# Graph edge aggregation with normalisation, node selection and a routed feed-forward layer

A Trainium2 kernel in raw Bass, and a series of changes to it. Each change is traced through the code, then its result is given.

The kernel loads and transposes the edge lists in `prepare`, then walks them in `edge_sums` over `Q` steps of `SUPERS` groups, with the first `EARLY + 1` steps unrolled and the rest in a `Fori`. A value `flag` chooses between a path that loads 128-row windows of `x` and a general path that gathers rows. The Pool engine adds message rows into four DRAM tables by accumulating transfers: `place` picks the table and its add count, `table_added` orders adds to one table, and `table_cleared` orders the first add after the nine zeroing transfers of that table. `combine` sums the tables, multiplies by `W`, normalises and stores the rows, `choose` finds the kept nodes by a radix search, and `ffn` gathers them and adds its result into the output. Within each block, engines are ordered by explicit semaphores.

## The inputs

The reference program's inputs, by name, type and shape:

~~~text
x: float32 [12500, 256]
src: int32 [212500]
dst: int32 [212500]
edge_weight: float32 [212500]
L0_gnn_W: float32 [256, 256]
L0_gnn_bias: float32 [256]
L0_ffn_attention_mask: float32 [8, 1, 1, 512]
L0_ffn_wr: float32 [256, 1]
L0_ffn_br: float32 [1]
L0_ffn_w1: float32 [256, 1024]
L0_ffn_b1: float32 [1024]
L0_ffn_w2: float32 [1024, 256]
L0_ffn_b2: float32 [256]
~~~

## The kernel

This version passes the check below. Parts that the changes do not touch are left out, as marked.

~~~python
from contextlib import ExitStack
import concourse.bass as bass
from concourse import mybir
P = 128
F32 = mybir.dt.float32
F32R = mybir.dt.float32r
BF16 = mybir.dt.bfloat16
I32 = mybir.dt.int32
ALU = mybir.AluOpType
ACT = mybir.ActivationFunctionType
AX = mybir.AxisListType
EPS = 1e-5
TABLES = 4
EARLY = 1
CLEAR_ROWS = 11
EDGES_PER_SUPER = 1024
CH = EDGES_PER_SUPER // P
SUPERS = 2
BATCH = 4
TG = 4
WEIGHTS = 8
NFIELD = 5
SRC, REL, WGT, SPARE, DST = range(NFIELD)
PAIRS = ((0, 0), (0, 1), (1, 0))
def is_zero(value):
    return isinstance(value, int) and value == 0
class Steps:
    def __init__(self, engine, sem):
        self.engine, self.sem, self.base, self.k = engine, sem, 0, 0
    def rebase(self, base):
        self.base, self.k = base, 0
    def wait(self, instruction):
        instruction.then_inc(self.sem, 1)
        self.k += 1
        self.engine.wait_ge(self.sem, self.base + self.k)
def wait_if(engine, sem, value):
    if not isinstance(value, int) or value > 0:
        engine.wait_ge(sem, value)
def build_constants(nc, k, sem):
    g = nc.gpsimd
# ... lines 41 to 55 left out
    st.wait(g.memset(k["eps"][:], EPS))
    st.wait(g.memset(k["zero"][:], 0.0))
    return st.k
def build(nc, x, src, dst, wgt, W, bias, wr, br, w1, b1, w2, b2, out):
    N, D = x.shape
    E = src.shape[0]
    H = w1.shape[1]
    KD, KH = D // P, H // P
    NT = -(-N // P)
    LAST = N - (NT - 1) * P
    GROUPS = NT // TG
    TAIL = NT - GROUPS * TG
    S = -(-E // EDGES_PER_SUPER)
    S += S % SUPERS
    Q = S // SUPERS
    OVER = S * EDGES_PER_SUPER - E
    BATCHES = SUPERS * CH // BATCH
    NCH = SUPERS * CH
    KEPT = max(1, int(0.5 * N)) - 1
    SLOTS = -(-KEPT // P)
    SG = SLOTS // TG
    STAIL = SLOTS - SG * TG
    assert Q <= P and OVER < EDGES_PER_SUPER and GROUPS % 2 == 0 and TAIL and SG % 2 == 0 and STAIL == 1
    CLEARS = -(-(N + P) // (P * CLEAR_ROWS))
    ROWS = CLEARS * P * CLEAR_ROWS
    assert ROWS >= N + P and ROWS >= NT * P
    xn_dram = nc.dram_tensor("xn_rows", [NT * P, D], F32, kind="Internal").ap()
    tables = [nc.dram_tensor(f"aggregate{i}", [ROWS, D], F32, kind="Internal").ap() for i in range(TABLES)]
    def tile_rows(a, g, tiles=TG):
        return a[bass.ds(g * (TG * P), tiles * P), :].rearrange("(t p) d -> p t d", p=P)
    with ExitStack() as whole:
        def sb(ctx, name, shape, dt=F32):
            return ctx.enter_context(nc.sbuf_tensor(name, shape, dt))
        def sem(name):
            return whole.enter_context(nc.semaphore(name))
        consts = {
            "ident": sb(whole, "ident", [P, P]),
            "lower": sb(whole, "lower", [P, P]),
# ... lines 94 to 98 left out
        }
        ident, lower, before, ones = (consts[n] for n in ("ident", "lower", "before", "ones"))
        row, col = consts["row"], consts["col"]
        w1_parts = sb(whole, "w1_parts", [P, 2, KD, H], F32R)
        w2_parts = sb(whole, "w2_parts", [P, 2, KH, D], F32R)
# ... lines 104 to 110 left out
        weights_loaded = sem("weights_loaded")
        table_cleared = [sem(f"table_cleared{i}") for i in range(TABLES)]
        table_added = [sem(f"table_added{i}") for i in range(TABLES)]
        CONSTS = 11
        held = sem("held")
        def hold(engine):
            engine.sem_inc(held, 1)
        eps = consts["eps"]
        with ExitStack() as edge_ctx:
            consts["zero"] = sb(edge_ctx, "zero", [P, CLEAR_ROWS * D])
            edges = sb(edge_ctx, "edges", [P, Q + 1, SUPERS, NFIELD, CH])
            window_row = sb(edge_ctx, "window_row", [1, Q + 1, SUPERS], I32)
            flag = sb(edge_ctx, "flag", [1, 1], I32)
            prepare(nc, locals())
            edge_sums(nc, locals())
        with ExitStack() as late:
            kept_row = sb(late, "kept_row", [P, (SG + 2) * TG], I32)
            base_stored = sem("base_stored")
            with ExitStack() as middle:
                base = sb(middle, "base", [P, NT, D])
                wts = sb(middle, "wts", [P, NT])
                combine(nc, locals())
                choose(nc, locals())
            ffn(nc, locals())
def clear(sp, v, t, z):
    rows = P * CLEAR_ROWS
    sp.dma_start(v["tables"][t][z * rows:(z + 1) * rows, :].rearrange("(p r) d -> p (r d)", r=CLEAR_ROWS),
                 v["consts"]["zero"][:]).then_inc(v["table_cleared"][t], 16)
def prepare(nc, v):
    (src, dst, wgt, consts, edges, window_row, flag, tables, table_cleared, sem, sb) = (
        v[n] for n in "src dst wgt consts edges window_row flag tables table_cleared sem sb".split())
    N, D, Q, OVER, KD = (v[n] for n in "N D Q OVER KD".split())
    ident, zero, col = consts["ident"], consts["zero"], consts["col"]
    consts_ready, weights_loaded = v["consts_ready"], v["weights_loaded"]
    E1 = EDGES_PER_SUPER
    with ExitStack() as c:
        src_i = sb(c, "src_i", [Q, SUPERS, E1], I32)
        dst_i = sb(c, "dst_i", [Q, SUPERS, E1], I32)
        lists = [sb(c, n, [Q, SUPERS, E1]) for n in ("src_f", "rel_f", "wgt_f", "dst_f")]
        src_f, rel_f, wgt_f, dst_f = lists
        fields = (SRC, REL, WGT, DST)
        lo = sb(c, "lo", [Q, SUPERS])
        hi = sb(c, "hi", [Q, SUPERS])
        spread = sb(c, "spread", [Q, SUPERS])
        first = sb(c, "first", [Q, SUPERS])
        wide = sb(c, "wide", [Q, SUPERS])
        wide_row = sb(c, "wide_row", [1, SUPERS, Q])
        any_wide = sb(c, "any_wide", [1, 1])
        spare = sb(c, "spare", [P, 1])
        w1_sb = sb(c, "w1_sb", [P, KD, v["H"]])
        w2_sb = sb(c, "w2_sb", [P, v["KH"], D])
        BANKS = 4
        turn_ps = [c.enter_context(nc.psum_tensor(f"turn_ps{i}", [P, 4, P], F32)) for i in range(BANKS)]
# ... lines 164 to 171 left out
        meta_read = sem("meta_read")
        split_step = sem("split_step")
        dve_step = sem("prepare_dve_step")
        NTURN = len(lists) * SUPERS * (CH // 4)
        LIST_DMAS = 4
        block = c.enter_context(nc.Block())
        @block.gpsimd
        def _(pool):
            n = build_constants(nc, consts, consts_ready)
            assert n == v["CONSTS"]
            pool.wait_ge(weights_loaded, 16 * WEIGHTS)
            for n, (w, parts) in enumerate(((w1_sb, v["w1_parts"]), (w2_sb, v["w2_parts"]))):
                nc.gpsimd.tensor_copy(parts[:, 0, :, :], w[:]).then_inc(split_step, 1)
                pool.wait_ge(split_step, n + 1)
                nc.gpsimd.tensor_tensor(parts[:, 1, :, :], w[:], parts[:, 0, :, :].bitcast(F32), ALU.subtract)
        @block.sync
        def _(sp):
            for a, t, loaded in ((dst, dst_i, dst_loaded), (src, src_i, src_loaded), (wgt, wgt_f, wgt_loaded)):
                sp.dma_start(t[0:1, 0, :], a[0:E1].rearrange("(o e) -> o e", o=1)).then_inc(loaded, 16)
                sp.dma_start(t[0:1, 1, :], a[E1 - OVER:2 * E1 - OVER].rearrange("(o e) -> o e", o=1)).then_inc(loaded, 16)
                for q0, q1 in ((1, 8), (8, Q)):
                    sp.dma_start(t[q0:q1, :, :], a[q0 * SUPERS * E1 - OVER:q1 * SUPERS * E1 - OVER]
                                 .rearrange("(q g e) -> q g e", g=SUPERS, e=E1)).then_inc(loaded, 16)
            sp.wait_ge(consts_ready, v["CONSTS"])
            for t in range(TABLES // 2):
                for z in range(v["CLEARS"]):
                    clear(sp, v, t, z)
        @block.scalar
        def _(act):
            for a, t in ((v["w1"].rearrange("(k p) n -> p k n", p=P), w1_sb),
                         (v["w2"].rearrange("(k p) n -> p k n", p=P), w2_sb),
                         (v["W"].rearrange("(k p) n -> p k n", p=P), v["W_sb"]),
                         (v["b2"].partition_broadcast(P), v["b2_sb"]),
                         (v["wr"].rearrange("n o -> (n o)").partition_broadcast(P), v["wr_sb"]),
                         (v["br"].partition_broadcast(P), v["br_sb"]),
                         (v["bias"].partition_broadcast(P), v["bias_sb"])):
                act.dma_start(t[:], a).then_inc(weights_loaded, 16)
            with nc.allow_non_contiguous_dma(reason="the bias of the first product, once"):
                act.dma_start(v["b1_sb"][:], v["b1"].rearrange("(c p) -> p c", p=P)).then_inc(weights_loaded, 16)
            for n in range(NTURN):
                f, g, half = n // (SUPERS * 2), n // 2 % SUPERS, n % 2
                act.wait_ge(turned, n + 1)
                act.activation(edges[:, 0:Q, g, fields[f], 4 * half:4 * half + 4],
                               turn_ps[n % BANKS][:, :, 0:Q].rearrange("p k q -> p q k"), ACT.Copy).then_inc(turn_copied, 1)
        @block.vector
        def _(dve):
            st = Steps(dve, dve_step)
            vec = nc.vector
            vec.memset(edges[:, Q, :, :, :], 0.0)
            vec.memset(window_row[0:1, Q:Q + 1, :], 0)
            dve.wait_ge(dst_loaded, 16 * LIST_DMAS)
            st.wait(vec.tensor_copy(dst_f[:], dst_i[:]))
            vec.tensor_reduce(lo[:], dst_f[:], op=ALU.min, axis=AX.X)
            st.wait(vec.tensor_reduce(hi[:], dst_f[:], op=ALU.max, axis=AX.X))
            st.wait(vec.tensor_scalar(first[:], lo[:], float(N - P), None, ALU.min))
            st.wait(vec.tensor_tensor(spread[:], hi[:], first[:], ALU.subtract))
            vec.tensor_scalar(wide[:], spread[:], float(P), None, ALU.is_ge).then_inc(lists_ready, 1)
            for g in range(SUPERS):
                last = vec.tensor_scalar(rel_f[:, g, :], dst_f[:, g, :], first[:, g:g + 1], None, ALU.subtract)
            last.then_inc(rel_ready, 1)
            dve.wait_ge(src_loaded, 16 * LIST_DMAS)
            vec.tensor_copy(src_f[:], src_i[:]).then_inc(rel_ready, 1)
            dve.wait_ge(wgt_loaded, 16 * LIST_DMAS)
            vec.memset(wgt_f[0:1, 0, E1 - OVER:E1], 0.0).then_inc(rel_ready, 1)
            dve.wait_ge(meta_turned, 1)
            vec.tensor_copy(window_row[0:1, 0:Q, :].rearrange("o q g -> o g q"), turn_ps[0][0:1, 0:SUPERS, 0:Q])
            vec.tensor_copy(wide_row[:], turn_ps[1][0:1, 0:SUPERS, 0:Q]).then_inc(meta_read, 1)
            dve.wait_ge(meta_read, 1)
            st.wait(vec.tensor_reduce(any_wide[:], wide_row[:].rearrange("o g q -> o (g q)"), op=ALU.max, axis=AX.X))
            vec.tensor_copy(flag[:], any_wide[:])
            dve.wait_ge(consts_ready, v["CONSTS"])
            st.wait(vec.tensor_scalar(spare[:], col[:], float(N), None, ALU.add))
            dve.wait_ge(turn_copied, NTURN)
            for g in range(SUPERS):
                vec.tensor_scalar(edges[:, 0:Q, g, SPARE, :], edges[:, 0:Q, g, SRC, :], -1.0, spare[:], ALU.mult, ALU.add)
        @block.tensor
        def _(pe):
            t = nc.tensor
            pe.wait_ge(consts_ready, v["CONSTS"])
            pe.wait_ge(lists_ready, 1)
            for g in range(SUPERS):
                t.transpose(turn_ps[0][0:1, g, 0:Q], first[:, g:g + 1], ident[0:Q, 0:Q])
                last = t.transpose(turn_ps[1][0:1, g, 0:Q], wide[:, g:g + 1], ident[0:Q, 0:Q])
            last.then_inc(meta_turned, 1)
            pe.wait_ge(rel_ready, 3)
            pe.wait_ge(meta_read, 1)
            for n in range(NTURN):
                f, g, half = n // (SUPERS * 2), n // 2 % SUPERS, n % 2
                wait_if(pe, turn_copied, n + 1 - BANKS)
                for k in range(4):
                    e0 = (4 * half + k) * P
                    last = t.transpose(turn_ps[n % BANKS][:, k, 0:Q], lists[f][:, g, e0:e0 + P], ident[0:Q, 0:Q])
                last.then_inc(turned, 1)
def edge_sums(nc, v):
    hold = v['hold']
    (x, consts, edges, window_row, flag, tables, table_cleared, table_added, sem, sb) = (
        v[n] for n in "x consts edges window_row flag tables table_cleared table_added sem sb".split())
    N, D, Q, NCH, BATCHES, ROWS = (v[n] for n in "N D Q NCH BATCHES ROWS".split())
    ident, lower, row = consts["ident"], consts["lower"], consts["row"]
    PER_SUPER = CH // BATCH
    with ExitStack() as c:
        def ps(name, shape):
            return c.enter_context(nc.psum_tensor(name, shape, F32))
# ... lines 275 to 285 left out
        std = sb(c, "std", [P, BATCH])
        gathered = sb(c, "gathered", [P, SUPERS, CH, D])
        target = sb(c, "target", [P, SUPERS, CH], I32)
        put_row = sb(c, "put_row", [P, NCH], I32)
        msg = sb(c, "msg", [P, 2 * BATCH, D])
        src_ps = [ps(f"src_ps{i}", [P, BATCH, P]) for i in range(2)]
        mix_ps = [ps(f"mix_ps{i}", [P, BATCH, P]) for i in range(2)]
        msg_ps = [ps(f"msg_ps{i}", [P, 2, D]) for i in range(4)]
        cur_ready = sem("cur_ready")
        src_turned = sem("src_turned")
        picked = sem("picked")
        rows_ready = sem("rows_ready")
        mix_done = sem("mix_done")
        mix_copied = sem("mix_copied")
        msg_done = sem("msg_done")
        msg_copied = sem("msg_copied")
        window_loaded = [sem(f"window_loaded{i}") for i in range(SUPERS)]
        target_ready = sem("target_ready")
        window_ready = sem("window_ready")
        mv_ready = sem("mv_ready")
        std_ready = sem("std_ready")
        rows_gathered = [sem(f"rows_gathered{i}") for i in range(SUPERS)]
        edge_step = sem("edge_dve_step")
        block = c.enter_context(nc.Block())
        def steps(engine, body, first=0):
            for q in range(first, EARLY + 1):
                body(q)
            with engine.Fori(EARLY + 1, Q) as q:
                body(q)
        def place(t, j):
            if isinstance(t, int) and t < EARLY * BATCHES:
                return j % (TABLES // 2), 2 * t + j // (TABLES // 2)
            return j, t + (EARLY * BATCHES if j < TABLES // 2 else -EARLY * BATCHES)
        def wait_added(engine, t, j):
            table, adds = place(t, j)
            engine.wait_ge(table_added[table], 16 * (adds + 1))
        def vector_body(dve, general):
            vec = nc.vector
            st = Steps(dve, edge_step)
            def window_stats(q, g):
                dve.wait_ge(window_loaded[g], 16 * (q + 1))
                return vec.bn_stats(stats[:, 0, :], raw[:, g, :])
            def window_norm(q, g):
                wait_if(dve, msg_done, 2 * PER_SUPER * (SUPERS * q + g - 1))
                vec.tensor_scalar(window[:, g, :], raw[:, g, :], mv[:, 0, 0:1], std[:, 0:1],
                                  ALU.subtract, ALU.mult).then_inc(window_ready, 1)
            def norm_gathered(q, g, hb):
                t = PER_SUPER * (SUPERS * q + g) + hb
                if hb == 0:
                    dve.wait_ge(rows_gathered[g], 16 * CH * (q + 1))
                rows = gathered[:, g, hb * BATCH:(hb + 1) * BATCH, :]
                for k in range(BATCH):
                    last = vec.bn_stats(stats[:, k, :], rows[:, k, :])
                st.wait(last)
                hold(dve)
# ... lines 341 to 345 left out
                for k in range(BATCH):
                    last = vec.tensor_scalar(rows[:, k, :], rows[:, k, :], mv[:, k, 0:1], std[:, k:k + 1],
                                             ALU.subtract, ALU.mult)
                last.then_inc(window_ready, 1)
            def body(q):
                for g in range(SUPERS):
                    dve.wait_ge(cur_ready, SUPERS * q + g + 1)
# ... lines 353 to 402 left out
            if not general:
                st.wait(window_stats(0, 0))
                vec.bn_aggr(mv[:, 0, :], stats[:, 0, :]).then_inc(mv_ready, 1)
            first = st.k
            for q in range(EARLY + 1):
                body(q)
                assert st.k == first + (q + 1) * a_step
            with dve.Fori(EARLY + 1, Q) as q:
                st.rebase(first + q * a_step)
                body(q)
        @block.vector
        def _(dve):
            wide = dve.value_load(flag[0:1, 0:1], min_val=0, max_val=1)
            with dve.If(wide):
                vector_body(dve, True)
            with dve.Else():
                vector_body(dve, False)
        def tensor_body(pe, general):
# ... lines 421 to 436 left out
            def message(t, q, bt):
# ... lines 438 to 444 left out
                for half in range(2):
# ... lines 446 to 452 left out
                    last.then_inc(msg_done, 1)
            def body(q):
                first = is_zero(q)
                for bt in range(BATCHES):
                    t = BATCHES * q + bt
                    sources(q, bt)
                    if general:
                        if not (first and bt < 1):
                            message(t - 1, q if bt >= 1 else q - 1, (bt - 1) % BATCHES)
                        continue
                    if not (first and bt < 1):
                        mix(t - 1, (bt - 1) % BATCHES)
                    if not (first and bt < 2):
                        message(t - 2, q if bt >= 2 else q - 1, (bt - 2) % BATCHES)
            steps(pe, body)
            end = BATCHES * Q
            if general:
                message(end - 1, Q - 1, BATCHES - 1)
            else:
                mix(end - 1, BATCHES - 1)
                message(end - 2, Q - 1, BATCHES - 2)
                message(end - 1, Q - 1, BATCHES - 1)
        @block.tensor
        def _(pe):
            wide = pe.value_load(flag[0:1, 0:1], min_val=0, max_val=1)
            with pe.If(wide):
                tensor_body(pe, True)
            with pe.Else():
                tensor_body(pe, False)
        def scalar_body(act, general):
# ... lines 483 to 500 left out
            def root(n, k):
                act.wait_ge(mv_ready, n + 1)
                act.activation(std[:, 0:k], mv[:, 0:k, 1], ACT.Sqrt, bias=v["eps"][:]).then_inc(std_ready, 1)
            def body(q):
                first = is_zero(q)
                for bt in range(BATCHES):
                    t = BATCHES * q + bt
                    if bt % PER_SUPER == 0:
                        next_fields(q, bt // PER_SUPER)
                    if general:
                        root(t, BATCH)
                        msg_copy(t, q, bt)
                        continue
                    if bt % PER_SUPER == 1:
                        root(SUPERS * q + bt // PER_SUPER + 1, 1)
                    mix_copy(t, bt)
                    if not (first and bt < 1):
                        msg_copy(t - 1, q, (bt - 1) % BATCHES)
            act.activation(cur[:, 0, :, :], edges[:, 0, 0, :, :], ACT.Copy).then_inc(cur_ready, 1)
            if not general:
                root(0, 1)
            steps(act, body)
            if not general:
                msg_copy(BATCHES * Q - 1, Q - 1, BATCHES - 1)
        @block.scalar
        def _(act):
            wide = act.value_load(flag[0:1, 0:1], min_val=0, max_val=1)
            with act.If(wide):
                scalar_body(act, True)
            with act.Else():
                scalar_body(act, False)
        @block.sync
        def _(sp):
            CLEARS = v["CLEARS"]
            def clear_rest(first, end):
                for z in range(first, end):
                    for t in range(TABLES // 2, TABLES):
                        wait_if(sp, table_cleared[t], 16 * z)
                        clear(sp, v, t, z)
            wide = sp.value_load(flag[0:1, 0:1], min_val=0, max_val=1)
            with sp.If(wide):
                clear_rest(0, CLEARS)
            with sp.Else():
                def load_window(q, g):
                    wait_if(sp, window_ready, SUPERS * (q - 1) + g + 1)
                    r0 = sp.value_load(window_row[0:1, bass.ds(q, 1), g], min_val=0, max_val=N - P)
                    sp.dma_start(raw[:, g, :], x[bass.ds(r0, P), :]).then_inc(window_loaded[g], 16)
                def body(q):
                    load_window(q, 1)
                    load_window(q + 1, 0)
                load_window(0, 0)
                body(0)
                clear_rest(0, CLEARS // 2)
                load_window(1, 1)
                clear_rest(CLEARS // 2, CLEARS)
                load_window(2, 0)
                steps(sp, body, 2)
        def add_to_table(pool, q, bt):
            t = BATCHES * q + bt
            pool.wait_ge(rows_ready, t + 1)
            for j in range(BATCH):
                if j % 2 == 0:
                    pool.wait_ge(msg_copied, 2 * t + j // 2 + 1)
                table, adds = place(t, j)
                if is_zero(adds):
                    pool.wait_ge(table_cleared[table], 16 * v["CLEARS"])
                wait_if(pool, table_added[table], 16 * adds)
                slot = bt * BATCH + j
                hold(pool)
                pool.indirect_dma_start(
                    out=tables[table], out_offset=bass.IndirectOffsetOnAxis(ap=put_row[:, slot:slot + 1], axis=0),
                    in_=msg[:, (bt % 2) * BATCH + j, :], in_offset=None,
                    compute_op=ALU.add).then_inc(table_added[table], 16)
        def gather_rows(pool, q, g):
            pool.wait_ge(target_ready, SUPERS * q + g + 1)
            wait_if(pool, msg_done, 2 * PER_SUPER * (SUPERS * (q - 1) + g + 1))
            for k in range(CH):
                hold(pool)
                pool.indirect_dma_start(
                    out=gathered[:, g, k, :], out_offset=None, in_=x,
                    in_offset=bass.IndirectOffsetOnAxis(ap=target[:, g, k:k + 1], axis=0)).then_inc(rows_gathered[g], 16)
        @block.gpsimd
        def _(pool):
            wide = pool.value_load(flag[0:1, 0:1], min_val=0, max_val=1)
            with pool.If(wide):
                def general_body(q):
                    for g in range(SUPERS):
                        gather_rows(pool, q, g)
                        for hb in range(PER_SUPER):
                            if g == 0 and not is_zero(q):
                                add_to_table(pool, q - 1, (SUPERS - 1) * PER_SUPER + hb)
                            elif g > 0:
                                add_to_table(pool, q, (g - 1) * PER_SUPER + hb)
                steps(pool, general_body)
                for hb in range(PER_SUPER):
                    add_to_table(pool, Q - 1, (SUPERS - 1) * PER_SUPER + hb)
            with pool.Else():
                def body(q):
                    for bt in range(BATCHES):
                        add_to_table(pool, q, bt)
                steps(pool, body)
            for j in range(BATCH):
                wait_added(pool, (Q - 1) * BATCHES + BATCHES - 1, j)
def combine(nc, v):
    hold = v['hold']
    (x, xn_dram, tables, sem, sb, base, wts, wr_sb, br_sb, bias_sb, tile_rows) = (
        v[n] for n in "x xn_dram tables sem sb base wts wr_sb br_sb bias_sb tile_rows".split())
    N, D, GROUPS, TAIL, LAST, NT, KD, W_sb = (v[n] for n in "N D GROUPS TAIL LAST NT KD W_sb".split())
    ident = v["consts"]["ident"]
    with ExitStack() as c:
        parts = sb(c, "parts", [P, 2, TABLES, TG, D])
        xb = sb(c, "xb", [P, 2, TG, D])
        x1 = sb(c, "x1", [P, 2, TG, D])
# ... lines 614 to 620 left out
        aggT_ps = [c.enter_context(nc.psum_tensor(f"aggT_ps{i}", [P, KD, TG * P], F32)) for i in range(2)]
        sum_ps = [c.enter_context(nc.psum_tensor(f"sum_ps{i}", [P, TG, D], F32)) for i in range(2)]
# ... lines 623 to 628 left out
        PAIRS_OF_GROUPS = GROUPS // 2
# ... lines 630 to 640 left out
        @block.sync
        def _(sp):
            def load_parts(i, b, tiles=TG):
                wait_if(sp, sums_turned, 2 * i + b - 1)
                for j in range(TABLES):
                    sp.dma_start(parts[:, b, j, 0:tiles, :], tile_rows(tables[j], 2 * i + b, tiles)).then_inc(parts_loaded[b], 16)
            def load_x(i, b, tiles=TG):
                wait_if(sp, x1_ready, 2 * i + b - 1)
                if tiles == TG:
                    sp.dma_start(xb[:, b, :, :], tile_rows(x, 2 * i + b)).then_inc(x_loaded[b], 16)
                else:
                    n0 = GROUPS * TG * P
                    sp.dma_start(xb[:, b, 0:tiles - 1, :], x[n0:n0 + (tiles - 1) * P, :]
                                 .rearrange("(t p) d -> p t d", p=P)).then_inc(x_loaded[b], 16)
                    sp.dma_start(xb[0:LAST, b, tiles - 1, :], x[N - LAST:N, :]).then_inc(x_loaded[b], 16)
            def body(i):
                load_parts(i + 1, 0)
                load_x(i, 1)
                load_parts(i + 1, 1)
                load_x(i + 1, 0)
            load_parts(0, 0)
            load_x(0, 0)
            load_parts(0, 1)
            body(0)
            with sp.Fori(1, PAIRS_OF_GROUPS - 1) as i:
                body(i)
            load_parts(PAIRS_OF_GROUPS, 0, TAIL)
            load_x(PAIRS_OF_GROUPS - 1, 1)
            load_x(PAIRS_OF_GROUPS, 0, TAIL)
        @block.tensor
        def _(pe):
            def turn_sums(i, b, tiles=TG):
                g = 2 * i + b
                pe.wait_ge(sums_ready, g + 1)
                wait_if(pe, aggT_copied, g - 1)
                for t in range(tiles):
                    for k in range(KD):
                        last = nc.tensor.transpose(aggT_ps[b][:, k, t * P:(t + 1) * P], parts[:, b, 0, t, k * P:(k + 1) * P],
                                                   ident[:])
                last.then_inc(sums_turned, 1)
            def product(i, b, tiles=TG):
                g = 2 * i + b
                pe.wait_ge(aggT_copied, g + 1)
                wait_if(pe, x1_ready, g - 1)
                for t in range(tiles):
                    for k in range(KD):
                        last = nc.tensor.matmul(sum_ps[b][:, t, :], lhsT=aggT[:, b, k, t * P:(t + 1) * P], rhs=W_sb[:, k, :],
                                                start=(k == 0), stop=(k == KD - 1))
                last.then_inc(product_done, 1)
            turn_sums(0, 0)
            turn_sums(0, 1)
            product(0, 0)
            with pe.Fori(1, GROUPS // 2) as i:
                turn_sums(i, 0)
                product(i - 1, 1)
                turn_sums(i, 1)
                product(i, 0)
            turn_sums(GROUPS // 2, 0, TAIL)
            product(GROUPS // 2 - 1, 1)
            product(GROUPS // 2, 0, TAIL)
        @block.scalar
        def _(act):
            def root(i, b, tiles=TG):
                act.wait_ge(mv_ready, 2 * i + b + 1)
                act.activation(std[:, b, 0:tiles], mv[:, b, 0:tiles, 1], ACT.Sqrt, bias=v["eps"][:]).then_inc(std_ready, 1)
            def store(i, b, tiles=TG):
                act.wait_ge(xn_ready, 2 * i + b + 1)
                act.dma_start(tile_rows(xn_dram, 2 * i + b, tiles), xn[:, b, 0:tiles, :]).then_inc(xn_stored[b], 16)
            def aggT_copy(i, b, tiles=TG):
                g = 2 * i + b
                act.wait_ge(sums_turned, g + 1)
                wait_if(act, product_done, g - 1)
                act.activation(aggT[:, b, :, 0:tiles * P], aggT_ps[b][:, :, 0:tiles * P], ACT.Copy).then_inc(aggT_copied, 1)
            def body(i):
                aggT_copy(i, 1)
                root(i, 0)
                if not isinstance(i, int):
                    store(i - 1, 1)
                aggT_copy(i + 1, 0)
                root(i, 1)
                store(i, 0)
            aggT_copy(0, 0)
            body(0)
            with act.Fori(1, PAIRS_OF_GROUPS - 1) as i:
                body(i)
            last = PAIRS_OF_GROUPS - 1
            aggT_copy(last, 1)
            root(last, 0)
            store(last - 1, 1)
            aggT_copy(last + 1, 0, TAIL)
            root(last, 1)
            store(last, 0)
            root(last + 1, 0, TAIL)
            store(last, 1)
            store(last + 1, 0, TAIL)
            act.wait_ge(xn_stored[0], 16 * (GROUPS // 2 + 1))
            act.wait_ge(xn_stored[1], 16 * (GROUPS // 2))
        @block.gpsimd
        def _(pool):
            def add_pair(i, b, tiles=TG):
                pool.wait_ge(parts_loaded[b], 16 * TABLES * (i + 1))
                nc.gpsimd.tensor_tensor(parts[:, b, 2, 0:tiles, :], parts[:, b, 2, 0:tiles, :], parts[:, b, 3, 0:tiles, :],
                                        ALU.add).then_inc(pair_added, 1)
            def add_bias(i, b, tiles=TG):
# ... lines 745 to 755 left out
            add_pair(0, 1)
            def body(i):
                add_pair(i + 1, 0)
                if not isinstance(i, int):
                    keep_base(i - 1, 0)
                add_bias(i, 1)
                add_pair(i + 1, 1)
                if not isinstance(i, int):
                    keep_base(i - 1, 1)
                add_bias(i + 1, 0)
            body(0)
            with pool.Fori(1, PAIRS_OF_GROUPS - 1) as i:
                body(i)
            last = PAIRS_OF_GROUPS - 1
            add_pair(last + 1, 0, TAIL)
# ... lines 771 to 778 left out
        def _(dve):
# ... lines 780 to 783 left out
            def add_parts(i, b, tiles=TG):
                g = 2 * i + b
                dve.wait_ge(parts_loaded[b], 16 * TABLES * (i + 1))
                part = parts[:, b, :, 0:tiles, :]
                st.wait(vec.tensor_tensor(part[:, 0], part[:, 0], part[:, 1], ALU.add))
                dve.wait_ge(pair_added, g + 1)
# ... lines 790 to 805 left out
            def normalise(i, b, tiles=TG):
# ... lines 807 to 821 left out
                else:
                    vec.tensor_scalar(wts[:, NT - tiles:NT - 1], wcur[:, 0:tiles - 1], br_sb[:], None, ALU.add)
                    vec.tensor_scalar(wts[0:LAST, NT - 1:NT], wcur[0:LAST, tiles - 1:tiles], br_sb[0:LAST, :], None, ALU.add)
            def body(i):
                add_parts(i + 1, 0)
                statistics(i, 0)
                if not isinstance(i, int):
                    normalise(i - 1, 1)
                add_parts(i + 1, 1)
                statistics(i, 1)
                normalise(i, 0)
            add_parts(0, 0)
            add_parts(0, 1)
            body(0)
            first, a_step = st.k, 6 + 2
            with dve.Fori(1, PAIRS_OF_GROUPS - 1) as i:
                st.rebase(first + (i - 1) * a_step)
                body(i)
                assert st.k == a_step
            last_pair = PAIRS_OF_GROUPS - 1
            st.rebase(first + (last_pair - 1) * a_step)
            add_parts(last_pair + 1, 0, TAIL)
            statistics(last_pair, 0)
# ... lines 845 to 850 left out
def choose(nc, v):
    (out, sem, sb, base, wts, kept_row, consts) = (v[n] for n in "out sem sb base wts kept_row consts".split())
    N, D, NT, LAST, KEPT, SLOTS, base_stored = (v[n] for n in "N D NT LAST KEPT SLOTS base_stored".split())
    before, ones, row, col = (consts[n] for n in ("before", "ones", "row", "col"))
    DIGITS, RADIX = 8, 4
    PART = 14
    assert NT % PART == 0
    with ExitStack() as c:
        def ps(name, shape):
            return c.enter_context(nc.psum_tensor(name, shape, F32))
# ... lines 861 to 865 left out
        cand = sb(c, "cand", [P, RADIX - 1])
        steps = sb(c, "steps", [P, RADIX - 1])
        found = [sb(c, f"found{i}", [P, 1]) for i in range(2)]
        unit = [sb(c, f"unit{i}", [P, 1]) for i in range(2)]
# ... lines 870 to 905 left out
        @block.sync
        def _(sp):
            sp.dma_start(out[0:N - LAST, :].rearrange("(t p) d -> p t d", p=P), base[:, 0:NT - 1, :]).then_inc(base_stored, 16)
            sp.dma_start(out[N - LAST:N, :], base[0:LAST, NT - 1, :]).then_inc(base_stored, 16)
            sp.wait_ge(base_stored, 32)
        @block.gpsimd
        def _(pool):
            for n in range(NT // PART):
                pool.wait_ge(tile_placed, n + 1)
                nc.gpsimd.tensor_scalar(number[:, n % 2, :, 1, :], in_tile[:, n % 2, :, :], col[:], None, ALU.mult).then_inc(place_ready, 1)
        @block.scalar
        def _(act):
            for n in range(NT // PART):
                act.wait_ge(tile_placed, n + 1)
                for j in range(PART):
                    last = act.activation(number[:, n % 2, j, 0, :], in_tile[:, n % 2, j, :], ACT.Copy,
                                          scale=float(n * PART + j))
                last.then_inc(tile_numbered, 1)
        @block.tensor
        def _(pe):
            t = nc.tensor
            with pe.Fori(0, 2 * DIGITS) as n:
                pe.wait_ge(counted, n + 1)
                t.matmul(tot_ps[:], lhsT=ones[:], rhs=cnt[:], start=True, stop=True).then_inc(totalled, 1)
            pe.wait_ge(ready, 1)
            t.matmul(all_ps[:], lhsT=ones_b[:], rhs=above[:], start=True, stop=True)
            for n, mask in enumerate((tied, chosen)):
                pe.wait_ge(ready, n + 1)
                t.matmul(col_ps[:], lhsT=mask[:], rhs=ones_b[:, 0:1], start=True, stop=True).then_inc(summed, 1)
                pe.wait_ge(spread, n + 1)
                t.matmul(rank_ps[:], lhsT=before[:], rhs=mask[:], start=True, stop=False)
                t.matmul(rank_ps[:], lhsT=total_b[:], rhs=before[0:NT, 0:NT], start=False, stop=True).then_inc(ranked, 1)
            for n in range(NT // PART):
                pe.wait_ge(hot, n + 1)
                pe.wait_ge(place_ready, n + 1)
                pe.wait_ge(tile_numbered, n + 1)
                for j in range(PART):
                    last = t.matmul(num_ps[:], lhsT=in_slot[:, n % 2, j, :], rhs=number[:, n % 2, j, :, :],
                                    start=(n == 0 and j == 0), stop=(n == NT // PART - 1 and j == PART - 1))
                last.then_inc(packed, 1)
        @block.vector
        def _(dve):
# ... lines 948 to 962 left out
            for half in range(2):
# ... lines 964 to 968 left out
                st.wait(vec.tensor_scalar(cand[:], row[:, 1:RADIX], float(RADIX ** (DIGITS - 1)), None, ALU.mult))
                first = st.base + st.k
                with dve.Fori(0, DIGITS // 2) as i:
                    st.rebase(first + i * 6)
                    for odd in range(2):
                        old, new = odd, 1 - odd
# ... lines 975 to 978 left out
                        st.wait(vec.tensor_scalar(unit[new][:], unit[old][:], 1.0 / RADIX, None, ALU.mult))
                        vec.tensor_scalar(steps[:], row[:, 1:RADIX], unit[new][:], found[old][:], ALU.mult, ALU.add)
                        dve.wait_ge(totalled, 2 * i + (DIGITS * half + odd + 1))
                        st.wait(vec.tensor_scalar(reached[:], tot_ps[:], float(KEPT), 0.0, ALU.is_ge, ALU.add, accum_out=digit[:]))
                        vec.scalar_tensor_tensor(out=found[new][:], in0=digit[:], scalar=unit[old][:], in1=found[old][:],
                                                 op0=ALU.mult, op1=ALU.add)
                        st.wait(vec.scalar_tensor_tensor(out=cand[:], in0=digit[:].to_broadcast([P, RADIX - 1]),
                                                         scalar=unit[old][:], in1=steps[:], op0=ALU.mult, op1=ALU.add))
                st.rebase(first + DIGITS * 3)
            top = found[0]
# ... lines 989 to 1020 left out
def ffn(nc, v):
# ... lines 1022 to 1024 left out
    N, D, NT, KD, KH, KEPT, SLOTS, SG = (v[n] for n in "N D NT KD KH KEPT SLOTS SG".split())
    ident = consts["ident"]
    LAST_SLOTS = KEPT - (SLOTS - 1) * P
    with ExitStack() as c:
        def ps(name, shape):
            return c.enter_context(nc.psum_tensor(name, shape, F32))
# ... lines 1031 to 1057 left out
        HALF = SG // 2
        @block.gpsimd
        def _(pool):
            def gather(i, b, tiles=TG):
                g = 2 * i + b
                pool.wait_ge(from_ready, g + 1)
                wait_if(pool, xg_turned, g - 1)
                wait_if(pool, routed, g - 1)
                for k in range(tiles):
                    hold(pool)
                    pool.indirect_dma_start(
                        out=xg[:, b, k, :], out_offset=None, in_=xn_dram,
                        in_offset=bass.IndirectOffsetOnAxis(ap=from_row[:, b, k:k + 1], axis=0)).then_inc(xg_loaded[b], 16)
            def add(i, b, tiles=TG):
                g = 2 * i + b
                pool.wait_ge(y_ready, g + 1)
                for k in range(tiles):
                    n = P if tiles == TG else LAST_SLOTS
                    hold(pool)
                    pool.indirect_dma_start(
                        out=out, out_offset=bass.IndirectOffsetOnAxis(ap=to_row[0:n, b, k:k + 1], axis=0),
                        in_=y[0:n, b, k, :], in_offset=None,
                        compute_op=ALU.add).then_inc(y_added[b], 16)
            gather(0, 0)
            gather(0, 1)
            with pool.Fori(1, HALF) as i:
                for b in range(2):
                    gather(i, b)
                    add(i - 1, b)
            gather(HALF, 0, 1)
            add(HALF - 1, 0)
            add(HALF - 1, 1)
            add(HALF, 0, 1)
            pool.wait_ge(y_added[0], 16 * (TG * HALF + 1))
            pool.wait_ge(y_added[1], 16 * TG * HALF)
# ... lines 1093 to 1205 left out
        def _(act):
            def gelu(i, b, tiles=TG):
                g = 2 * i + b
                for m in range(KH):
                    act.wait_ge(up_done, KH * g + m + 1)
                    wait_if(act, hidden_ready, KH * g + m - 1)
                    act.activation(act_out[:, m % 2, 0:tiles * P], up_ps[m % 2][:, 0:tiles * P], ACT.Gelu_apprx_tanh,
                                   bias=b1_sb[:, m:m + 1]).then_inc(gelu_done, 1)
            gelu(0, 0)
            gelu(0, 1)
            with act.Fori(1, HALF) as i:
                gelu(i, 0)
                gelu(i, 1)
            gelu(HALF, 0, 1)
_INS = ["x", "src", "dst", "edge_weight", "L0_gnn_W", "L0_gnn_bias", "L0_ffn_wr", "L0_ffn_br", "L0_ffn_w1",
        "L0_ffn_b1", "L0_ffn_w2", "L0_ffn_b2"]
_OUTS = [((12500, 256), "float32")]
def kernel(**inputs):
# ... lines 1224 to 1229 left out
    for name in _INS:
        a = _np.ascontiguousarray(inputs[name])
        arrays[f"in_{name}"] = a
        args.append(nc.dram_tensor(f"in_{name}", a.shape, _mybir.dt.from_np(a.dtype), kind="ExternalInput").ap())
    for i, (shape, dtype) in enumerate(_OUTS):
        args.append(nc.dram_tensor(f"out_{i}", shape, _mybir.dt.from_np(_np.dtype(dtype)), kind="ExternalOutput").ap())
# ... lines 1236 to 1239 left out
~~~

## The check

Each version is built for the chip and then run in the instruction-level simulator with its race detector on. The run must end, and the outputs must be finite and agree with the reference within bounds. A version can fail by a data race (a PSUM bank conflict among them), a semaphore race, a deadlock, NaN or inf, wrong values, a read of memory that it has not written, or a refusal by the build. The simulator fills memory that was never written with NaN and refuses most reads of bytes that still belong to an earlier tile.

## Change 1, to the kernel above

~~~diff
--- before.py
+++ after.py
@@ -531,15 +531,16 @@
                 scalar_body(act, False)
         @block.sync
         def _(sp):
-            CLEARS = v["CLEARS"]
-            def clear_rest(first, end):
-                for z in range(first, end):
-                    for t in range(TABLES // 2, TABLES):
-                        wait_if(sp, table_cleared[t], 16 * z)
-                        clear(sp, v, t, z)
+            def clear_rest():
+                parts = [(t, z) for t in range(TABLES // 2, TABLES) for z in range(v["CLEARS"])]
+                for n, (t, z) in enumerate(parts):
+                    if n >= 2:
+                        t2, z2 = parts[n - 2]
+                        sp.wait_ge(table_cleared[t2], 16 * (z2 + 1))
+                    clear(sp, v, t, z)
             wide = sp.value_load(flag[0:1, 0:1], min_val=0, max_val=1)
             with sp.If(wide):
-                clear_rest(0, CLEARS)
+                clear_rest()
             with sp.Else():
                 def load_window(q, g):
                     wait_if(sp, window_ready, SUPERS * (q - 1) + g + 1)
@@ -550,11 +551,8 @@
                     load_window(q + 1, 0)
                 load_window(0, 0)
                 body(0)
-                clear_rest(0, CLEARS // 2)
-                load_window(1, 1)
-                clear_rest(CLEARS // 2, CLEARS)
-                load_window(2, 0)
-                steps(sp, body, 2)
+                clear_rest()
+                steps(sp, body, 1)
         def add_to_table(pool, q, bt):
             t = BATCHES * q + bt
             pool.wait_ge(rows_ready, t + 1)
~~~

The change rewrites `clear_rest` to clear tables 2 and 3 in turn, waiting before each clear for the one two earlier, and runs it whole between `body(0)` and `steps(sp, body, 1)`. Two things are to be checked: whether `table_cleared[t2]` reaching `16 * (z2 + 1)` proves that clear landed while the next is in flight, and whether `load_window` still loads each window once and in order.

`parts` lists (2, 0) to (2, 8) and then (3, 0) to (3, 8), since `CLEARS` is 9 for 12500 rows. At n = 2 the code takes t2 = 2 and z2 = 0, so the sync engine waits for `table_cleared[2]` at 16. It has by then issued (2, 0) and (2, 1) with no wait between them, and each adds 16 to that semaphore. The Trainium skill's DMA page states that the 16 is made of single increments from engines that finish independently, so two transfers in flight on one semaphore can reach 16 between them. The value does not prove that (2, 0) landed: this is a race on `table_cleared[2]`. A chip would lose nothing here, because the clears write disjoint rows and `add_to_table` awaits 144, the sum of all nine.

`load_window(0, 0)` is followed by `body(0)`, which loads (0, 1) and (1, 0). `steps(sp, body, 1)` runs `body(1)` for (1, 1) and (2, 0), and its `Fori` starts at 2 with (2, 1) and (3, 0). Each window is loaded once and in order, so only the first place breaks.

Verdict: it fails with a semaphore race.

Result: the version failed with a semaphore race.

~~~text
SemaphoreRace: SP (I-2316) waits for semaphore $104 table_cleared2 >= 16, which can be met by SP (I-2313) (incremented it to 16) and also by SP (I-2314) (incremented it to 32): on hardware the wait may pass after either.
~~~

## Change 2, to the kernel above

~~~diff
--- before.py
+++ after.py
@@ -549,12 +549,7 @@
                     load_window(q, 1)
                     load_window(q + 1, 0)
                 load_window(0, 0)
-                body(0)
-                clear_rest(0, CLEARS // 2)
-                load_window(1, 1)
-                clear_rest(CLEARS // 2, CLEARS)
-                load_window(2, 0)
-                steps(sp, body, 2)
+                steps(sp, body)
         def add_to_table(pool, q, bt):
             t = BATCHES * q + bt
             pool.wait_ge(rows_ready, t + 1)
~~~

The change replaces the interleaved window loads and `clear_rest` calls in the `Else` branch of the sync engine with `steps(sp, body)`, leaving the `If` branch as it was. Two things are to be checked: whether the sequence of `load_window` calls still covers every window once in order, and whether `table_cleared[2]` and `table_cleared[3]` reach the `16 * CLEARS` that `add_to_table` awaits on the `Else` path.

`load_window(0, 0)` comes first, `body(0)` loads (0, 1) and (1, 0), and `body(1)` loads (1, 1) and (2, 0). The `Fori` from 2 continues with (q, 1) and (q + 1, 0), and its last prefetch uses row `Q` of `window_row`, which `prepare` set to 0. The windows are covered once and in order, so this place holds.

`prepare` clears `range(TABLES // 2)`, which is tables 0 and 1. Tables 2 and 3 are cleared only by `clear_rest`, which is now called only under `with sp.If(wide)`. With `flag` 0 the sync engine takes `Else`, and `table_cleared[2]` stays at 0.

On the Pool queue, `BATCHES` is 4, so t = 0 to 3 uses tables 0 and 1. At q = 1, bt = 0, t is 4 and `place` takes its second case: j = 0 and j = 1 give add 8 of tables 0 and 1, and j = 2 gives table 2 with 4 - 4 = 0. `is_zero(adds)` holds, so Pool waits for `16 * v["CLEARS"]`, which is 144. No instruction still to come on this path raises the semaphore. Pool never issues that add, never reaches its closing `wait_added` calls, and the run cannot end.

Verdict: it deadlocks.

Result: the version deadlocked.

~~~text
DeadlockException: Deadlock detected!
simulate(): machine quiescent with 5 timeline(s) still parked — deadlock:
  The program has branches, so an instruction said to be still to come may never run.
  Core 0: PL is stuck at I-3096 (EventSemaphore, just before kernel.py:565): table_cleared2 (Sem104) is 0 and must be >= 144. SP I-2235 (DMACopy, kernel.py:137) would have added 16, but SP has gone past it and it hasn't run.
  Core 0: SP is stuck at I-6243 (FusedRegOps, just before kernel.py:546): window_ready (Sem133) is 5 and must be >= 6. DVE I-1072 (TensorScalarPtr, kernel.py:330) adds 1 on each pass of its loop, and DVE is stuck in that loop at I-1085; 1 more instruction would add to it.
[cut]
~~~

## Change 3, to the kernel above

~~~diff
--- before.py
+++ after.py
@@ -11,7 +11,7 @@
 AX = mybir.AxisListType
 EPS = 1e-5
 TABLES = 4
-EARLY = 1
+EARLY = 2
 CLEAR_ROWS = 11
 EDGES_PER_SUPER = 1024
 CH = EDGES_PER_SUPER // P
@@ -307,8 +307,8 @@
         rows_gathered = [sem(f"rows_gathered{i}") for i in range(SUPERS)]
         edge_step = sem("edge_dve_step")
         block = c.enter_context(nc.Block())
-        def steps(engine, body, first=0):
-            for q in range(first, EARLY + 1):
+        def steps(engine, body):
+            for q in range(EARLY + 1):
                 body(q)
             with engine.Fori(EARLY + 1, Q) as q:
                 body(q)
@@ -531,15 +531,9 @@
                 scalar_body(act, False)
         @block.sync
         def _(sp):
-            CLEARS = v["CLEARS"]
-            def clear_rest(first, end):
-                for z in range(first, end):
-                    for t in range(TABLES // 2, TABLES):
-                        wait_if(sp, table_cleared[t], 16 * z)
-                        clear(sp, v, t, z)
             wide = sp.value_load(flag[0:1, 0:1], min_val=0, max_val=1)
             with sp.If(wide):
-                clear_rest(0, CLEARS)
+                sp.nop()
             with sp.Else():
                 def load_window(q, g):
                     wait_if(sp, window_ready, SUPERS * (q - 1) + g + 1)
@@ -549,12 +543,7 @@
                     load_window(q, 1)
                     load_window(q + 1, 0)
                 load_window(0, 0)
-                body(0)
-                clear_rest(0, CLEARS // 2)
-                load_window(1, 1)
-                clear_rest(CLEARS // 2, CLEARS)
-                load_window(2, 0)
-                steps(sp, body, 2)
+                steps(sp, body)
         def add_to_table(pool, q, bt):
             t = BATCHES * q + bt
             pool.wait_ge(rows_ready, t + 1)
~~~

The change sets `EARLY` to 2, removes `clear_rest` from both sync branches of `edge_sums`, and leaves the clearing loop in `prepare` over `TABLES // 2` tables. Two things are to be checked: whether `place` gives consecutive add counts per table across the new boundary, and whether each table that `add_to_table` uses has a clear that raises its `table_cleared` to `16 * CLEARS`.

`EARLY * BATCHES` is now 2 * 4 = 8. For t = 0 to 7, `place` gives tables 0 and 1 the adds 2t and 2t + 1, which are 0 to 15. At t = 8 the second case gives tables 0 and 1 add 8 + 8 = 16 and tables 2 and 3 add 0. The unrolled steps are q = 0, 1 and 2, so t = 8 is still a plain integer, and later t use the same case. The counts are consecutive, so this place holds.

`prepare` still runs `for t in range(TABLES // 2)`, so `clear` is called for tables 0 and 1 alone. `clear_rest` is gone; the sync engine now runs `sp.nop()` under `If` and only window loads under `Else`. Nothing in the program adds to `table_cleared[2]` or `table_cleared[3]`.

At q = 2, bt = 0, j = 2, Pool has table 2 with adds equal to 0, so `is_zero(adds)` makes it wait for 16 * 9 = 144 on a semaphore that stays at 0. `general_body(2)` reaches the same call in its g = 1 turn, so both values of `flag` stop here. The add is never issued, `table_added[2]` stays at 0, and Pool's closing `wait_added` is never reached: a deadlock.

Verdict: it deadlocks.

Result: the version deadlocked.

~~~text
DeadlockException: Deadlock detected!
simulate(): machine quiescent with 5 timeline(s) still parked — deadlock:
  The program has branches, so an instruction said to be still to come may never run.
  Core 0: PL is stuck at I-3855 (EventSemaphore, just before kernel.py:559): table_cleared2 (Sem104) is 0 and must be >= 144. Nothing found on this core adds to it.
  Core 0: PE is stuck at I-2023 (EventSemaphore, just before kernel.py:434): picked (Sem124) is 12 and must be >= 13. DVE I-1348 (TensorScalarPtr, kernel.py:395) would add 1, but comes 5 instructions after I-1343, where DVE is stuck; 3 more instructions would add to it.
[cut]
~~~

## Change 4, to the kernel above

~~~diff
--- before.py
+++ after.py
@@ -11,7 +11,7 @@
 AX = mybir.AxisListType
 EPS = 1e-5
 TABLES = 4
-EARLY = 1
+EARLY = 2
 CLEAR_ROWS = 11
 EDGES_PER_SUPER = 1024
 CH = EDGES_PER_SUPER // P
@@ -132,10 +132,6 @@
                 combine(nc, locals())
                 choose(nc, locals())
             ffn(nc, locals())
-def clear(sp, v, t, z):
-    rows = P * CLEAR_ROWS
-    sp.dma_start(v["tables"][t][z * rows:(z + 1) * rows, :].rearrange("(p r) d -> p (r d)", r=CLEAR_ROWS),
-                 v["consts"]["zero"][:]).then_inc(v["table_cleared"][t], 16)
 def prepare(nc, v):
     (src, dst, wgt, consts, edges, window_row, flag, tables, table_cleared, sem, sb) = (
         v[n] for n in "src dst wgt consts edges window_row flag tables table_cleared sem sb".split())
@@ -193,9 +189,11 @@
                     sp.dma_start(t[q0:q1, :, :], a[q0 * SUPERS * E1 - OVER:q1 * SUPERS * E1 - OVER]
                                  .rearrange("(q g e) -> q g e", g=SUPERS, e=E1)).then_inc(loaded, 16)
             sp.wait_ge(consts_ready, v["CONSTS"])
-            for t in range(TABLES // 2):
+            for t in range(TABLES):
                 for z in range(v["CLEARS"]):
-                    clear(sp, v, t, z)
+                    rows = P * CLEAR_ROWS
+                    sp.dma_start(tables[t][z * rows:(z + 1) * rows, :].rearrange("(p r) d -> p (r d)", r=CLEAR_ROWS),
+                                 zero[:]).then_inc(table_cleared[t], 16)
         @block.scalar
         def _(act):
             for a, t in ((v["w1"].rearrange("(k p) n -> p k n", p=P), w1_sb),
@@ -307,8 +305,8 @@
         rows_gathered = [sem(f"rows_gathered{i}") for i in range(SUPERS)]
         edge_step = sem("edge_dve_step")
         block = c.enter_context(nc.Block())
-        def steps(engine, body, first=0):
-            for q in range(first, EARLY + 1):
+        def steps(engine, body):
+            for q in range(EARLY + 1):
                 body(q)
             with engine.Fori(EARLY + 1, Q) as q:
                 body(q)
@@ -531,15 +529,9 @@
                 scalar_body(act, False)
         @block.sync
         def _(sp):
-            CLEARS = v["CLEARS"]
-            def clear_rest(first, end):
-                for z in range(first, end):
-                    for t in range(TABLES // 2, TABLES):
-                        wait_if(sp, table_cleared[t], 16 * z)
-                        clear(sp, v, t, z)
             wide = sp.value_load(flag[0:1, 0:1], min_val=0, max_val=1)
             with sp.If(wide):
-                clear_rest(0, CLEARS)
+                sp.nop()
             with sp.Else():
                 def load_window(q, g):
                     wait_if(sp, window_ready, SUPERS * (q - 1) + g + 1)
@@ -549,12 +541,7 @@
                     load_window(q, 1)
                     load_window(q + 1, 0)
                 load_window(0, 0)
-                body(0)
-                clear_rest(0, CLEARS // 2)
-                load_window(1, 1)
-                clear_rest(CLEARS // 2, CLEARS)
-                load_window(2, 0)
-                steps(sp, body, 2)
+                steps(sp, body)
         def add_to_table(pool, q, bt):
             t = BATCHES * q + bt
             pool.wait_ge(rows_ready, t + 1)
~~~

The change sets `EARLY` to 2 and moves the clearing of all four tables into `prepare`, removing `clear` and `clear_rest`. Two things are to be checked: whether `add_to_table` waits for the full `table_cleared` count before the first add to each table on both branches, and whether `place` keeps each table's `table_added` count consecutive where the static steps with `EARLY` at 2 meet the `Fori`.

`prepare` now issues nine transfers for each of the four tables, every one adding 16, so each `table_cleared` ends at exactly 144. They start after `consts_ready` reaches 11, whose last step is the memset of `zero`, and `zero` lives in `edge_ctx`, which spans `edge_sums`. Pool waits for 144 when `adds` is the integer 0. That is t = 0 with j = 0 and 1 for tables 0 and 1, and t = 8 with j = 2 and 3 for tables 2 and 3. `body(2)` reaches t = 8 under `Else`, and `general_body(2)` reaches it at g = 1 under `If`; both are unrolled. The total proves all nine clears landed, and no later clear exists.

For t = 0 to 7, tables 0 and 1 take adds 2t and 2t + 1, ending at 15. At t = 8 they take 16, while tables 2 and 3 take 0. Under `Else` the `Fori` begins at t = 12, with add 20 after 19 and add 4 after 3. Under `If` it begins at t = 10, with 18 after 17 and 2 after 1. Each add therefore waits for exactly the adds before it, and the closing `wait_added` calls cover the last one on every table.

Verdict: it passes the check.

Result: the version passed the check.
